# A change to a kernel

A Trainium2 kernel in Tile for eight cores. Each change is traced through the code before it is run; then its result is given, and at the end why.

## The inputs

From the reference program:

~~~python
kernel_name = 'mk_xattn_seq_d2_seqx_r2_b4c051'
~~~

The reference program's inputs, by name, type and shape, before any split over the cores:

~~~text
x: bfloat16 [4, 1024, 512]
ctx_1024: bfloat16 [4, 64, 512]
L0_xattn_Wq_s: bfloat16 [16, 512, 32]
L0_xattn_bq_s: bfloat16 [16, 32]
L0_xattn_Wk_s: bfloat16 [16, 512, 32]
L0_xattn_bk_s: bfloat16 [16, 32]
L0_xattn_Wv_s: bfloat16 [16, 512, 32]
L0_xattn_bv_s: bfloat16 [16, 32]
L0_xattn_W1: bfloat16 [512, 512]
L0_xattn_b1: bfloat16 [512]
L0_xattn_g1: bfloat16 [512]
L0_xattn_be1: bfloat16 [512]
L0_xattn_Wq_c: bfloat16 [16, 512, 32]
L0_xattn_bq_c: bfloat16 [16, 32]
L0_xattn_Wk_c: bfloat16 [16, 512, 32]
L0_xattn_bk_c: bfloat16 [16, 32]
L0_xattn_Wv_c: bfloat16 [16, 512, 32]
L0_xattn_bv_c: bfloat16 [16, 32]
L0_xattn_W2: bfloat16 [512, 512]
L0_xattn_b2: bfloat16 [512]
L0_xattn_g2: bfloat16 [512]
L0_xattn_be2: bfloat16 [512]
L0_xattn_g3: bfloat16 [512]
L0_xattn_be3: bfloat16 [512]
L0_xattn_Wf1: bfloat16 [512, 2048]
L0_xattn_bf1: bfloat16 [2048]
L0_xattn_Wf2: bfloat16 [2048, 512]
L0_xattn_bf2: bfloat16 [512]
L1_xattn_Wt: bfloat16 [512, 512]
L1_xattn_bt: bfloat16 [512]
L1_xattn_Wv: bfloat16 [512, 512]
L1_xattn_bv: bfloat16 [512]
L1_xattn_Wg: bfloat16 [512, 1024]
L1_xattn_bg: bfloat16 [512]
L1_xattn_gamma: bfloat16 [512]
L1_xattn_beta: bfloat16 [512]
~~~

## The kernel

This version passes the check below.

~~~python
import numpy as np
import ml_dtypes
from concourse import mybir, bass
from concourse.libnrt import PhysicalAddress, get_dma_mask_from_physical, logical_to_physical_core_id
F = mybir.ActivationFunctionType
A = mybir.AluOpType
AX = mybir.AxisListType
BF = mybir.dt.bfloat16
F32 = mybir.dt.float32
SC = float(np.sqrt(32.0))
SAFE = 1e30
def input_shard_spec():
    b = (("core_a", "core_b"), None, None)
    return {"x": b, "ctx_1024": b}
def phys_of(arm, rank):
    return logical_to_physical_core_id(arm.logical - arm.logical % 8 + rank, arm.node_id_4, trn_type="TRN2")
def xfer(arm, rank, src, dst, sem, n):
    m = get_dma_mask_from_physical(arm.pa.phys, phys_of(arm, rank))
    es = [e for e in range(16) if m >> e & 1][:n]
    assert len(es) == n
    pa = PhysicalAddress.from_phys(phys_of(arm, rank))
    return bass.RemoteDMATransfer(dma_engine_mask=sum(1 << e for e in es), srcs=[src],
                                  dsts=[bass.Dst(dst, rid=pa.rid, pnc=pa.pnc, write_sem=sem)])
def const_arrays():
    i128 = np.eye(128)
    mask = np.zeros((3, 128, 128))
    for k in range(128):
        mask[0, k, k + 1:] = 1
        mask[1:, k, k:] = 1
    E = np.zeros((128, 4, 32))
    SEL = np.zeros((128, 4, 128))
    SEC = np.zeros((128, 4, 128))
    EC = np.zeros((128, 2, 32))
    for g in range(4):
        E[:, g, g] = 1
        for r in range(4):
            SEL[32 * r + g, g, 32 * r:32 * r + 32] = 1
            SEC[32 * g + r, g, 32 * r:32 * r + 32] = 1
            hp, i = divmod(r, 2)
            EC[64 * i:64 * i + 64, hp, r] = 1
    E[:, 0, 4:] = 1
    EC[:, 0, 4:] = 1
    c2 = np.concatenate([E.reshape(128, -1), SEL.reshape(128, -1), EC.reshape(128, -1), SEC.reshape(128, -1)], 1)
    b = ml_dtypes.bfloat16
    return i128.astype(b), mask.astype(b), c2.astype(b)
def kernel(tc, ins, outs):
    nc = tc.nc
    out = outs[0]
    L0 = lambda n: ins["L0_xattn_" + n]
    L1 = lambda n: ins["L1_xattn_" + n]
    identd, maskd, c2d = [nc.inline_tensor(a, name=n) for a, n in zip(const_arrays(), ("identd", "maskd", "c2d"))]
    with tc.sbuf_pool(name="sb", bufs=1) as sb, tc.psum_pool(name="ps", bufs=1) as pp, \
            nc.allow_non_contiguous_dma("parameter columns"):
        KS = sb.tile([128, 2, 2, 4, 256], BF, name="KS")
        Vb = sb.tile([128, 2, 4, 512], BF, name="Vb")
        A8 = sb.tile([128, 8], F32, name="A8")
        every = sb.tile([128, 8, 4, 512], BF, name="every")
        evM = sb.tile([128, 8, 384], BF, name="evM")
        shared = [evM[:], KS[:, 1], Vb[:, 1], A8[:, 4:8], every[:]]
        with tc.collective(replica_groups=[list(range(8))], shared_outs=shared, sems=10) as cc:
            body(tc, nc, ins, out, L0, L1, identd, maskd, c2d, sb, pp, KS, Vb, A8, every, evM, cc)
def body(tc, nc, ins, out, L0, L1, identd, maskd, c2d, sb, pp, KS, Vb, A8, every, evM, cc):
    V, S, T, G = nc.vector, nc.scalar, nc.tensor, nc.gpsimd
    dma = nc.sync.dma_start
    def st(shape, dt, name, tag=None, bufs=1):
        return sb.tile(shape, dt, name=name, tag=tag or name, bufs=bufs)
    def mmt(shape, dt=F32, tag="mm"):
        return pp.tile(shape, dt, name=tag, tag=tag, bufs={"O": 1, "D": 1, "mm": 2, "s": 4}[tag])
    def mm(o, lhsT, rhs, start, stop):
        T.matmul(o, lhsT=lhsT, rhs=rhs, start=start, stop=stop, skip_group_check=True)
    def send_pair(src, dst, i, n=16):
        for arm in tc.SwitchCoreId([mybir.EngineType.Pool], n=128):
            r = arm.logical % 8
            cc.remote_dma_fused([xfer(arm, r ^ 1, src, dst, cc.sems[i].sem, n)])
        cc.wait_inc(cc.sems[i], n, acquire=[dst])
    S.preload_act_table_set("natural_log_exp_and_others")
    zt = st([128, 512], BF, "zt", "Pc")
    V.memset(zt[:], 0.0)
    eps = st([128, 1], F32, "eps")
    V.memset(eps[:], 1e-5)
    mhalf = st([128, 1], F32, "mhalf")
    V.memset(mhalf[:], -0.5)
    ident = st([128, 128], BF, "ident")
    S.dma_start(out=ident[:], in_=identd[:, :])
    def col4(n, eng):
        a = st([128, 4], BF, n + "b")
        eng.dma_start(out=a[:], in_=L0(n).rearrange("(p j) -> p j", j=4))
        return a
    def wqkv(n, tag, gate=None, eng=nc.sync, parts=1):
        w = st([128, 16, 4, 32], BF, n, tag)
        if gate is not None:
            V.tensor_copy(w[0:1, 0, 0, 0:1], gate)
        k = 16 // parts
        for i in range(parts):
            (eng if i == 0 else nc.sync).dma_start(out=w[:, k * i:k * i + k],
                                                   in_=L0(n)[k * i:k * i + k].rearrange("h (p j) d -> p h j d", j=4))
        return w
    def wfull(ap, n, k, tag=None, gate=None):
        w = st([128, k, ap.shape[1]], BF, n, tag)
        if gate is not None:
            V.tensor_copy(w[0:1, 0, 0:1], gate)
        dma(out=w[:], in_=ap.rearrange("(g p) n -> p g n", p=128))
        return w
    bcr = {}
    def row_bc(n, ap, tag=None):
        bcr[n] = st([128, 512], BF, n + "_bc", tag)
        dma(out=bcr[n][:], in_=ap)
    pid = nc.sync.partition_id()
    xt = st([128, 4, 512], BF, "xt")
    xsrc = ins["x"][0].rearrange("(t p two) c -> two p t c", p=128, two=2)[bass.ds(pid % 2, 1)].rearrange("o p t c -> p (o t) c")
    for t in range(4):
        dma(out=xt[:, t, :], in_=xsrc[:, t, :])
    gb = {n: col4(n, S) for n in ("g1", "be1")}
    Wk = wqkv("Wk_s", "wA", None, S, 2)
    Wq = wqkv("Wq_s", "wC")
    Wv = wqkv("Wv_s", "wB")
    NR = 32
    PR = st([NR, 128], BF, "PR")
    row = 0
    cidx = {}
    for n, src, k in (("bq_s", L0("bq_s").rearrange("h d -> (h d)"), 4), ("bq_c", L0("bq_c").rearrange("h d -> (h d)"), 4),
                      ("bf1", L0("bf1"), 16), ("bv", L1("bv"), 4), ("bt", L1("bt"), 4)):
        dma(out=PR[row:row + k, :], in_=src.rearrange("(g p) -> g p", p=128))
        cidx[n] = row
        row += k
    row_bc("bv_s", L0("bv_s").rearrange("h d -> (h d)").partition_broadcast(128))
    mask = st([128, 2, 128], BF, "mask")
    dma(out=mask[:, 1, :], in_=maskd[bass.ds(pid % 2, 1)].rearrange("o p c -> (o p) c"))
    dma(out=mask[:, 0, :], in_=maskd[2])
    c2 = st([128, 128 + 512 + 64 + 512], BF, "c2")
    dma(out=c2[:], in_=c2d[:, :])
    E_ = [c2[:, 32 * g:32 * g + 32] for g in range(4)]
    SEL = [c2[:, 128 + 128 * g:256 + 128 * g] for g in range(4)]
    EC = [c2[:, 640 + 32 * q:672 + 32 * q] for q in range(2)]
    SEC = [c2[:, 704 + 128 * g:832 + 128 * g] for g in range(4)]
    for n in ("g2", "be2", "g3", "be3"):
        gb[n] = col4(n, nc.sync)
    ctx = st([64, 512], BF, "ctx")
    dma(out=ctx[:], in_=ins["ctx_1024"][0])
    bgr = st([1, 64], BF, "bgr")
    dma(out=bgr[:], in_=L1("bg").rearrange("(r n) -> r n", n=64)[bass.ds(pid, 1)])
    gf = {n: st([128, 4], F32, n + "f") for n in gb}
    KcBD = st([128, 4, 2, 128], BF, "KcBD")
    VcBD = st([128, 4, 2, 128], BF, "VcBD")
    G.memset(KcBD[:], 0.0)
    G.memset(VcBD[:], 0.0)
    onef = st([128, 128], F32, "onef")
    G.memset(onef[:], 1.0)
    one1 = st([1, 128], BF, "one1")
    G.memset(one1[:], 1.0)
    identf = st([128, 128], F32, "identf")
    G.tensor_copy(identf[:], ident[:])
    def stats(src):
        s6 = st([128, 6], F32, "s6", bufs=4)
        mv = st([128, 2], F32, "mv", bufs=6)
        V.bn_stats(s6[:], src)
        V.bn_aggr(mv[:], s6[:])
        return mv
    def rstd_act(mv):
        S.activation(mv[:, 1:2], mv[:, 1:2], F.Ln, bias=eps[:])
        S.activation(mv[:, 1:2], mv[:, 1:2], F.Exp, scale=-0.5)
    def rstd_pool(mv):
        G.tensor_scalar(mv[:, 1:2], mv[:, 1:2], 1e-5, None, op0=A.add)
        G.tensor_tensor(mv[:, 1:2], mv[:, 1:2], mhalf[:], op=A.pow)
    def ln_norm(src, rstd, eng=V):
        mv = stats(src)
        rstd(mv)
        xn = st([128, 512], BF, "xn", bufs=3)
        eng.tensor_scalar(xn[:], src, mv[:, 0:1], mv[:, 1:2], op0=A.subtract, op1=A.mult)
        return xn
    def transpose2(xns, tags=("mm", "mm")):
        pTs = [mmt([128, 2, 256], BF, tag=g) for g in tags]
        for j in range(4):
            for i, xn in enumerate(xns):
                T.transpose(pTs[j // 2][:, j % 2, 128 * i:128 * i + 128], xn[:, j::4], ident[:])
        return pTs
    def gain_T(pTs, n, dst, engs):
        g, be = gf["g" + n], gf["be" + n]
        for j in range(4):
            src = pTs[j // 2][:, j % 2, :]
            if engs[j // 2] == "v":
                V.tensor_scalar(dst[:, j, :], src, g[:, j:j + 1], be[:, j:j + 1], op0=A.mult, op1=A.add)
            else:
                S.activation(dst[:, j, :], src, F.Identity, scale=g[:, j:j + 1], bias=be[:, j:j + 1])
    warm = mmt([128, 512], tag="O")
    for _ in range(14):
        mm(warm[:], zt[:, 0:128], zt[:], True, True)
    for n in ("g1", "be1"):
        S.copy(gf[n][:], gb[n][:])
    xT1 = st([128, 4, 512], BF, "xT1")
    QT = st([128, 4, 512], BF, "QT")
    def heads_T(w, xT, pss):
        for g in range(4):
            for j in range(4):
                for q in range(4):
                    mm(pss[g // 2][32 * q:32 * q + 32, g % 2, :], w[:, 4 * g + q, j, :], xT[:, j, :], j == 0, j == 3)
    def ln1(h):
        xns = [ln_norm(xt[:, 2 * h + i, :], rstd_act) for i in range(2)]
        gain_T(transpose2(xns, ("mm", "D")), "1", xT1[:, :, 256 * h:256 * h + 256], "sv")
    def keys(h, tags):
        pss = [mmt([128, 2, 256], tag=g) for g in tags]
        heads_T(Wk, xT1[:, :, 256 * h:256 * h + 256], pss)
        S.copy(KS[:, 0, h, 0:2, :], pss[0][:])
        V.tensor_copy(KS[:, 0, h, 2:4, :], pss[1][:])
        send_pair(KS[:, 0, h], KS[:, 1, h], h)
    def queries(h, tags):
        pss = [mmt([128, 2, 256], tag=g) for g in tags]
        heads_T(Wq, xT1[:, :, 256 * h:256 * h + 256], pss)
        for g in range(4):
            o = QT[:, g, 256 * h:256 * h + 256]
            if g < 2:
                S.activation(o, pss[0][:, g, :], F.Identity, bias=col("bq_s", g))
            else:
                V.tensor_scalar(o, pss[1][:, g % 2, :], col("bq_s", g), None, op0=A.add)
    def values(h):
        for t in (2 * h, 2 * h + 1):
            ps = mmt([128, 512])
            for j in range(4):
                mm(ps[:], xT1[:, j, 128 * t:128 * t + 128], Wv[:, :, j, :], j == 0, j == 3)
            V.tensor_tensor(Vb[:, 0, t, :], ps[:], bcr["bv_s"][:], op=A.add)
            if t % 2:
                send_pair(Vb[:, 0, 2 * h:2 * h + 2], Vb[:, 1, 2 * h:2 * h + 2], 2 + h)
            yield 1.1, 0
    ln1(0)
    keys(0, ("mm", "s"))
    ln1(1)
    dummy = st([1, 1], F32, "dummy")
    S.activation(dummy[:], xT1[0:1, 0, 256:257], F.Tanh)
    pcol = mmt([128, NR], BF, tag="D")
    T.transpose(pcol[:], PR[:], ident[0:NR, 0:NR])
    cols = st([128, NR], F32, "cols")
    V.tensor_copy(cols[:], pcol[:])
    col = lambda n, k: cols[:, cidx[n] + k:cidx[n] + k + 1]
    colh = st([128, NR], BF, "colh")
    V.tensor_copy(colh[:], cols[:])
    queries(0, ("mm", "s"))
    W = {}
    done = set()
    clk = {"t": 0.0}
    def late_prologue():
        W["1"] = wfull(L0("W1"), "W1", 4, None, KS[0:1, 0, 0, 3, 0:1])
        yield from values(0)
        done.add("v0")
        W["kc"] = wqkv("Wk_c", "Wkc", Vb[0:1, 0, 1, 0:1])
        keys(1, ("mm", "mm"))
        yield 2.2, 0
        W["vc"] = wqkv("Wv_c", "Wvc", KS[0:1, 0, 1, 3, 0:1])
        row_bc("b1", L0("b1")[:].partition_broadcast(128))
        row_bc("bv_c", L0("bv_c").rearrange("h d -> (h d)").partition_broadcast(128))
        row_bc("b2", L0("b2")[:].partition_broadcast(128))
        row_bc("bf2", L0("bf2")[:].partition_broadcast(128))
        yield from values(1)
        queries(1, ("mm", "mm"))
        yield 2.2, 0
        gate = Vb[0:1, 0, 3, 0:1]
        W["qc"] = wqkv("Wq_c", "wB", gate)
        W["2"] = wfull(L0("W2"), "W2", 4, "wA", gate)
        W["vl"] = wfull(L1("Wv"), "Wvl", 4, None, gate)
        W["t"] = wfull(L1("Wt"), "Wt", 4, None, gate)
        W["gs"] = st([64, 512], BF, "Wgs")
        dma(out=W["gs"][:], in_=L1("Wg").rearrange("(r p) c -> r p c", p=64)[bass.ds(pid, 1)].rearrange("o p c -> (o p) c")[:, 0:512])
        W["gv"] = wfull(L1("Wg")[:, 512:1024], "Wgv", 4, "wC", gate)
        W["f1"] = st([128, 4, 2048], BF, "Wf1")
        V.tensor_copy(W["f1"][0:1, 0, 0:1], gate)
        dma(out=W["f1"][:], in_=L0("Wf1").rearrange("(p j) n -> p j n", j=4))
        W["f2"] = wfull(L0("Wf2"), "Wf2", 16, None, gate)
        for t in range(4):
            G.tensor_tensor(R[:, t, :], xt[:, t, :], bcr["b1"][:], op=A.add)
        row_bc("gamma", L1("gamma")[:].partition_broadcast(128), "bv_s_bc")
        row_bc("beta", L1("beta")[:].partition_broadcast(128), "b1_bc")
        done.add("late")
        yield 0, 0
    OT = st([128, 4, 512], BF, "OT")
    fl = st([128, 4], F32, "fl")
    def recip(D, k):
        Rf = st([128, 256], F32, "Rf")
        V.reciprocal(Rf[:], D)
        Rb = st([128, 256], BF, "Rb")
        V.tensor_copy(Rb[:], Rf[:])
        V.tensor_scalar(Rf[:], Rb[:], 1.0 / SAFE, None, op0=A.is_ge)
        V.scalar_tensor_tensor(Rf[:], Rb[:], SAFE, Rf[:], op0=A.is_le, op1=A.mult, accum_out=fl[:, k:k + 1])
        return Rb
    def spread(Rb, Ou, dst, gg, sel):
        B = mmt([128, 2, 256])
        for k in range(2):
            mm(B[:, k, :], sel[2 * gg + k], Rb[:], True, True)
        V.tensor_tensor(dst[:, 2 * gg:2 * gg + 2, :], Ou[:, 2 * gg:2 * gg + 2, :], B[:], op=A.mult)
    heads = {}
    def layout(h, u):
        lay, off = [], 0
        for t in ([0, 1], [2, 3])[u]:
            lo = max(256 * h, 128 * t)
            lay.append((t, lo - 256 * h, 256 * h + 256 - lo, off))
            off += 256 * h + 256 - lo
        return lay, off
    def attn():
        ss = [(0, 0, 0), (1, 0, 0), (0, 1, 0), (2, 0, 0), (1, 1, 0), (3, 0, 0), (2, 1, 0), (3, 1, 0)]
        ss = [(0,) + q for q in ss] + [(1, g, sl, u) for g in range(4) for sl in range(2) for u in range(2)]
        vs = [(0, g, sl, 0) for g in range(4) for sl in range(2)] + ss[8:]
        P, ready, od = {}, {}, {}
        banks = [0.0] * 4
        act = 0.0
        units = [(q, r) for q in ss for r in range(4)]
        def values_of(q):
            h, g, sl, u = q
            lay, _ = layout(h, u)
            p = P.pop(q)
            if h not in od:
                od[h] = (pp.tile([128, 2, 256], F32, name="O", tag="O", bufs=1),
                         pp.tile([128, 256], F32, name="D", tag="D", bufs=1), st([128, 4, 256], BF, "Ou"))
            O, D, Ou = od[h]
            for t, lo, n, of in lay:
                first = t == 0 and sl == 0
                last = sl == 1 and t == 2 * h + 1
                for r in range(4):
                    mm(O[32 * r:32 * r + 32, g % 2, lo:], Vb[:, sl, t, 128 * g + 32 * r:128 * g + 32 * r + 32],
                       p[:, r, of:of + n], first, last)
                for r in range(4):
                    mm(D[32 * r:32 * r + 32, lo:], E_[g], p[:, r, of:of + n], first and g == 0, last and g == 3)
            if last:
                V.tensor_copy(Ou[:, g, :], O[:, g % 2, :])
                if g == 3:
                    heads[h] = (recip(D[:], h), Ou)
                    done.add(f"heads{h}")
        vi = 0
        for k in range(0, len(units), 3):
            grp = units[k:k + 3]
            if any(q[0] == 1 for q, _ in grp):
                yield "late"
            idx = [(k + m) % 4 for m in range(len(grp))]
            at = max(banks[b] for b in idx)
            if at > clk["t"]:
                yield 0, at - clk["t"]
            tiles = []
            for q, r in grp:
                if q not in P:
                    P[q] = st([128, 4, 512], BF, "P", bufs=4)
                tiles.append(pp.tile([128, 512], F32, name="s", tag="s", bufs=4))
            cost = 0.11
            for pc in range(2):
                for (q, r), Sp in zip(grp, tiles):
                    h, g, sl, u = q
                    t, lo, n, of = layout(h, u)[0][pc]
                    mm(Sp[:, of:of + n], KS[32 * r:32 * r + 32, sl, t // 2, g, 128 * (t % 2):128 * (t % 2) + 128],
                       QT[32 * r:32 * r + 32, g, 256 * h + lo:256 * h + lo + n], True, True)
                cost += n * 0.00051
            now = clk["t"] + cost + 0.15
            for (q, r), Sp, b in zip(grp, tiles, idx):
                h, g, sl, u = q
                lay, off = layout(h, u)
                S.activation(P[q][:, r, 0:off], Sp[:, 0:off], F.Exp, scale=SC)
                act = max(act, now) + 0.055 + 0.000835 * off
                banks[b] = act + 0.15
                if r == 3:
                    ready[q] = act + 0.2
                    for t, lo, n, of in lay:
                        if t >= 2 * h:
                            (G if t % 2 and h == 0 else V).tensor_tensor(P[q][:, :, of:of + 128], P[q][:, :, of:of + 128],
                                            mask[:, sl, :].unsqueeze(1).to_broadcast([128, 4, 128]), op=A.mult)
                            ready[q] += 0.5
            yield cost, 0
            while vi < len(vs) and vs[vi] in ready and (ready[vs[vi]] <= clk["t"] or k + 3 >= len(units)):
                if ready[vs[vi]] > clk["t"]:
                    yield 0, ready[vs[vi]] - clk["t"]
                if vi == 0:
                    yield "v0"
                values_of(vs[vi])
                vi += 1
                yield 0.6, 0
    R = st([128, 4, 512], F32, "R")
    def context():
        yield "late"
        ctxT = st([128, 4, 64], BF, "ctxT")
        pT = mmt([128, 4, 64], BF)
        for j in range(4):
            T.transpose(pT[:, j, :], ctx[:, j::4], ident[0:64, 0:64])
        V.tensor_copy(ctxT[:], pT[:])
        for n in ("g2", "be2", "g3", "be3"):
            S.copy(gf[n][:], gb[n][:])
        yield 0.5, 0.5
        ps = mmt([128, 4, 64])
        for g in range(4):
            for j in range(4):
                for q in range(4):
                    mm(ps[32 * q:32 * q + 32, g, :], W["kc"][:, 4 * g + q, j, :], ctxT[:, j, :], j == 0, j == 3)
        for r in range(4):
            V.tensor_copy(KcBD[32 * r:32 * r + 32, :, r // 2, 64 * (r % 2):64 * (r % 2) + 64], ps[32 * r:32 * r + 32])
        yield 0.5, 0.5
        ps = mmt([64, 4, 2, 2, 32])
        for j in range(4):
            mm(ps[:].rearrange("p a b c d -> p (a b c d)"), ctxT[:, j, :], W["vc"][:, :, j, :], j == 0, j == 3)
        for hp in range(2):
            for i in range(2):
                V.tensor_tensor(VcBD[64 * i:64 * i + 64, :, hp, 64 * hp + 32 * i:64 * hp + 32 * i + 32], ps[:, :, hp, i, :],
                                bcr["bv_c"][0:64].rearrange("p (g a b d) -> p g a b d", g=4, a=2, b=2)[:, :, hp, i, :], op=A.add)
        yield 0.5, 0.5
        done.add("context")
    L = {}
    def composite():
        yield "context"
        yield 0, 1.0
        mine = st([128, 384], BF, "mine")
        G.memset(mine[:, 256:384], 0.0)
        pT = mmt([128, 4, 64], BF)
        for k in range(4):
            T.transpose(pT[:, k, :], W["gs"][:, 128 * k:128 * k + 128], ident[0:64, 0:64])
        WgT = st([128, 4, 64], BF, "WgT")
        V.tensor_copy(WgT[:], pT[:])
        yield 0.3, 0.7
        ps = mmt([128, 4, 64])
        for j in range(4):
            for k in range(4):
                mm(ps[:, j, :], W["t"][:, k, j::4], WgT[:, k, :], k == 0, k == 3)
        V.tensor_copy(mine[:, 0:256], ps[:].rearrange("p j c -> p (j c)"))
        yield 0.6, 0
        ps = mmt([1, 64])
        for k in range(4):
            mm(ps[:], colh[:, cidx["bt"] + k:cidx["bt"] + k + 1], WgT[:, k, :], k == 0, False)
        mm(ps[:], one1[:, 0:1], bgr[:], False, True)
        V.tensor_copy(mine[0:1, 256:320], ps[:])
        V.tensor_tensor(mine[0:1, 320:384], ps[:], mine[0:1, 256:320], op=A.subtract)
        cc.remote_dma_broadcast_einops(evM[:], mine[:], remote_sem=cc.sems[9], repeat="R p f -> S p R f")
        cc.wait_inc(cc.sems[9], 16, acquire=[evM[:]])
        done.add("composite")
        yield 0.2, 0
    def vision():
        yield "composite"
        s64 = st([64, 128], BF, "s64")
        G.memset(s64[:], 1.0 / 64)
        ps = mmt([128, 512])
        mm(ps[:], s64[:], ctx[:], True, True)
        pooled = st([128, 512], F32, "pooled")
        V.tensor_copy(pooled[:], ps[:])
        vpc = st([128, 4], F32, "vpc")
        junk = L["junk"] = st([128, 512], BF, "junk")
        yield 0.3, 0.8
        def row_dots(a, b, acc):
            for t in range(4):
                V.tensor_tensor_reduce(out=junk[:], in0=a(t), in1=b, scale=1.0, scalar=0.0, op0=A.mult, op1=A.add,
                                       accum_out=acc[:, t:t + 1])
                yield 0, 1.2
        yield from row_dots(lambda t: W["vl"][:, t, :], pooled[:], vpc)
        V.tensor_tensor(vpc[:], vpc[:], cols[:, cidx["bv"]:cidx["bv"] + 4], op=A.add)
        vph4 = st([128, 4], F32, "vph4")
        V.tensor_scalar(vph4[:], vpc[:], 0.5, None, op0=A.mult)
        vd = tc.dram_tile([512], F32, name="vd")
        dma(out=vd.rearrange("(t p) -> p t", p=128), in_=vph4[:])
        vph = L["vph"] = st([128, 512], F32, "vph")
        dma(out=vph[:], in_=vd[:].partition_broadcast(128))
        vhl = st([128, 8], BF, "vhl")
        V.tensor_copy(vhl[:, 0:4], vpc[:])
        V.tensor_tensor(vhl[:, 4:8], vpc[:], vhl[:, 0:4], op=A.subtract)
        yield 0, 0.8
        ps = mmt([128, 512], tag="s")
        for k in range(8):
            mm(ps[:], vhl[:, k:k + 1].to_broadcast([128, 128]), W["t"][:, k % 4, :], k == 0, k == 7)
        u = L["u"] = st([128, 512], F32, "u")
        S.copy(u[:], ps[:])
        done.add("u")
        yield 2.3, 2.0
        W5 = L["W5"] = st([5, 512], BF, "W5")
        wd = tc.dram_tile([2, 512], BF, name="wd")
        for a in range(2):
            dma(out=W5[3 + a:4 + a, :], in_=evM[0:1, :, 256 + 64 * a:320 + 64 * a])
        wc = st([128, 4], F32, "wc")
        yield from row_dots(lambda t: W["gv"][:, t, :], vph[:], wc)
        V.tensor_scalar(wc[:], wc[:], 2.0, None, op0=A.mult)
        whl = st([128, 2, 4], BF, "whl")
        V.tensor_copy(whl[:, 0, :], wc[:])
        V.tensor_tensor(whl[:, 1, :], wc[:], whl[:, 0, :], op=A.subtract)
        for a in range(2):
            dma(out=wd[a].rearrange("(t p) -> p t", p=128), in_=whl[:, a, :])
        dma(out=W5[0:1, :], in_=wd[0:1, :])
        dma(out=W5[1:3, :], in_=wd[0:2, :])
        yield 0, 0
    xT3 = []
    def post(h):
        tl = (2 * h, 2 * h + 1)
        eng = "v" if h == 0 else "s"
        engs = "vv" if h == 0 else "sv"
        rstd = rstd_pool
        yield f"heads{h}"
        yield 0, 2.0
        Rb, Ou = heads[h]
        for gg in range(2):
            spread(Rb, Ou, OT[:, :, 256 * h:256 * h + 256], gg, SEL)
            yield 0.35, 0
        yield 0, 1.4
        xns = []
        for t in tl:
            ps = mmt([128, 512])
            for g in range(4):
                mm(ps[:], OT[:, g, 128 * t:128 * t + 128], W["1"][:, g, :], g == 0, g == 3)
            V.tensor_tensor(R[:, t, :], ps[:], R[:, t, :], op=A.add)
            xns.append(ln_norm(R[:, t, :], rstd))
            yield 1.1, 0
        yield 0, 3.5
        xT = st([128, 4, 256], BF, "xT", bufs=2)
        gain_T(transpose2(xns), "2", xT, engs)
        for t in tl:
            tc.keep_in_program_order(G.tensor_tensor(R[:, t, :], R[:, t, :], bcr["b2"][:], op=A.add))
        yield 0.7, 1.6
        QcT = st([128, 4, 256], BF, "QcT", "QcT")
        for gg in range(2):
            ps = mmt([128, 2, 256])
            for k in range(2):
                for j in range(4):
                    for q in range(4):
                        mm(ps[32 * q:32 * q + 32, k, :], W["qc"][:, 8 * gg + 4 * k + q, j, :], xT[:, j, :], j == 0, j == 3)
            for k in range(2):
                g = 2 * gg + k
                if eng == "v":
                    V.tensor_scalar(QcT[:, g, :], ps[:, k, :], col("bq_c", g), None, op0=A.add)
                else:
                    S.activation(QcT[:, g, :], ps[:, k, :], F.Identity, bias=col("bq_c", g))
            yield 1.2, 0 if gg == 0 else 0.9
        Pc = st([128, 8, 256], BF, "Pc", "Pc")
        for g in range(4):
            ps = mmt([128, 2, 256])
            for hp in range(2):
                mm(ps[:, hp, :], KcBD[:, g, hp, :], QcT[:, g, :], True, True)
            S.activation(Pc[:, 2 * g:2 * g + 2, :], ps[:], F.Exp, scale=SC)
            if g % 2:
                yield 0.6, 0.9
        D = mmt([128, 256])
        for hp in range(2):
            for g in range(4):
                mm(D[32 * g:32 * g + 32, :], EC[hp], Pc[:, 2 * g + hp, :], hp == 0, hp == 1)
        Rb = recip(D[:], 2 + h)
        done.add(f"cross{h}")
        yield 0.4, 0
        Ou = st([128, 4, 256], BF, "Ou2", "Ou2", 1)
        for gg in range(2):
            ps = mmt([128, 2, 256])
            for k in range(2):
                g = 2 * gg + k
                for hp in range(2):
                    mm(ps[:, k, :], VcBD[:, g, hp, :], Pc[:, 2 * g + hp, :], hp == 0, hp == 1)
            (V.tensor_copy if eng == "v" else S.copy)(Ou[:, 2 * gg:2 * gg + 2, :], ps[:])
            yield 0.6, 0 if gg == 0 else 1.8
        OcT = st([128, 4, 256], BF, "OcT", "QcT")
        for gg in range(2):
            spread(Rb, Ou, OcT, gg, SEC)
        yield 0.6, 1.5
        xns = []
        for i, t in enumerate(tl):
            ps = mmt([128, 512])
            for g in range(4):
                mm(ps[:], OcT[:, g, 128 * i:128 * i + 128], W["2"][:, g, :], g == 0, g == 3)
            V.tensor_tensor(R[:, t, :], ps[:], R[:, t, :], op=A.add)
            xns.append(ln_norm(R[:, t, :], rstd))
            yield 1.1, 0
        yield 0, 3.5
        if h == 0:
            xT3.append(st([128, 2, 4, 256], BF, "xT3", "xT1"))
        gain_T(transpose2(xns), "3", xT3[0][:, h], engs)
        for t in tl:
            tc.keep_in_program_order(G.tensor_tensor(R[:, t, :], R[:, t, :], bcr["bf2"][:], op=A.add))
        done.add(f"post{h}")
        yield 0.7, 1.6
    def ffn(h):
        yield "heads1"
        yield f"post{h}"
        yield 0, 1.6
        tl = (2 * h, 2 * h + 1)
        xT = xT3[0][:, h]
        hTs = [st([128, 4, 512], BF, "P", bufs=4) for _ in range(2)]
        hT = [hTs[m // 8][:].rearrange("p a c -> p (a c)")[:, 256 * (m % 8):256 * (m % 8) + 256] for m in range(16)]
        for mp in range(8):
            ps = mmt([128, 2, 256], tag="s")
            for k in range(2):
                m = 2 * mp + k
                for j in range(4):
                    mm(ps[:, k, :], W["f1"][:, j, 128 * m:128 * m + 128], xT[:, j, :], j == 0, j == 3)
                if k == 0:
                    yield 0.55, 0
            for k in range(2):
                m = 2 * mp + k
                if mp % 2:
                    V.tensor_scalar(hT[m], ps[:, k, :], col("bf1", m), 0.0, op0=A.add, op1=A.max)
                else:
                    S.activation(hT[m], ps[:, k, :], F.Relu, bias=col("bf1", m))
            yield 0.55, 0
        done.add(f"hid{h}")
        for i, t in enumerate(tl):
            ps = mmt([128, 512], tag="s")
            for m in range(16):
                mm(ps[:], hT[m][:, 128 * i:128 * i + 128], W["f2"][:, m, :], m == 0, m == 15)
                if m % 4 == 3:
                    yield 1.05, 0
            V.tensor_tensor(R[:, t, :], ps[:], R[:, t, :], op=A.add)
            done.add(f"x3{t}")
        yield 0, 0
    def agree():
        yield "u"
        for t in range(4):
            yield f"x3{t}"
            V.tensor_tensor_reduce(out=L["junk"][:], in0=R[:, t, :], in1=L["u"][:], scale=1.0, scalar=0.0, op0=A.mult, op1=A.add,
                                   accum_out=A8[:, t:t + 1])
    def guard():
        yield "cross1"
        yield 0, 1.0
        ps = mmt([1, 4], tag="mm")
        mm(ps[:], onef[:, 0:1], fl[:], True, True)
        bad = st([1, 2], F32, "bad")
        V.tensor_reduce(out=bad[:, 0:1], in_=ps[:], op=A.add, axis=AX.X)
        V.tensor_scalar(bad[:, 1:2], bad[:, 0:1], 4.0 * 128 * 256 - 0.5, None, op0=A.is_lt)
        badi = st([1, 1], mybir.dt.int32, "badi")
        V.tensor_copy(badi[:], bad[:, 1:2])
        L["flag"] = nc.values_load(badi[0:1, 0:1], min_val=0, max_val=1)
        yield 0, 0
    Z = {}
    def gate_pre(t):
        yield f"x3{t}"
        yield "hid1"
        yield 0, 0.8
        xn = st([128, 512], BF, "xn", bufs=3)
        V.tensor_copy(xn[:], R[:, t, :])
        yield 0, 0.6
        pT = mmt([128, 4, 128], BF, tag="s")
        for j in range(4):
            T.transpose(pT[:, j, :], xn[:, j::4], ident[:])
        xT = st([128, 4, 128], BF, "xTg", "xT", 2)
        S.copy(xT[:], pT[:])
        yield 0.35, 0.8
        if t not in Z:
            Z[t] = mmt([128, 512], tag=("O", "D", "mm", "mm")[t])
        ps = Z[t]
        for j in range(4):
            mm(ps[:], xT[:, j, :], evM[:, :, 64 * j:64 * j + 64], j == 0, False)
        yield 1.1, 0
    def guarded():
        ds = bass.ds
        loop = lambda n: tc.For_i(0, n, hint_engines=())
        s0, s1, so = [mmt([128, 512], tag="s") for _ in range(3)]
        sT = mmt([128, 8, 128], BF, "s")
        b1 = st([128, 512], BF, "gb1", "xn", 3)
        dma(out=b1[:], in_=L0("b1")[:].partition_broadcast(128))
        xn, xT = [st([128, 512], BF, n, "xn", 3) for n in ("gxn", "gxT")]
        x4 = xT[:].rearrange("p (j c) -> p j c", j=4)
        s6, mv, v = st([128, 6], F32, "gs6", "s6", 4), st([128, 2], F32, "gmv", "mv", 6), st([128, 6], F32, "gv", "s6", 4)
        sel, v16 = st([128, 4], F32, "gsel"), st([128, 16], F32, "gv16")
        MX = st([128, 2, 896], BF, "gMX", "Pc")
        sc = st([128, 2, 512], F32, "gsc", "P", 4)
        Kr, p = [st([128, 2, 512], BF, n, "xT", 2) for n in ("gKr", "gp")]
        pt = st([128, 8, 128], BF, "gpt", "Ou")
        Rt = st([128, 512], F32, "gRt", "Ou2")
        oq = st([128, 2, 4, 128], BF, "goq", "QcT")
        row = st([128, 512], BF, "grow", "Rf")
        w1k = st([128, 4, 128], BF, "gw", "Wgs")
        Vh = st([128, 2, 4, 32], BF, "gVh", "Rb")
        q2 = st([128, 2, 128], BF, "gq2")
        Q, hT = q2[:, 0], q2[:, 1]
        V.tensor_reduce(out=sel[:], in_=identf[:].rearrange("p (a b) -> p a b", b=32), op=A.add, axis=AX.X)
        G.memset(MX[:, :, 0:384], 0.0)
        G.memset(MX[:, :, 512:896], -1e30)
        for sl in range(2):
            T.transpose(sT[:, sl, :], mask[:, sl, :], ident[:])
        V.tensor_scalar(MX[:, :, 384:512], sT[:, 0:2, :], -1.0, 1e30, op0=A.add, op1=A.mult)
        def transposed(src, k, dst):
            for a in range(k):
                T.transpose(sT[:, a, :], src(a), ident[:])
            if dst is not None:
                S.copy(dst, sT[:, 0:k, :])
        def ln_T(n):
            V.bn_stats(s6[:], Rt[:])
            V.bn_aggr(mv[:], s6[:])
            rstd_pool(mv)
            V.tensor_scalar(xn[:], Rt[:], mv[:, 0:1], mv[:, 1:2], op0=A.subtract, op1=A.mult)
            transposed(lambda j: xn[:, j::4], 4, None)
            tmp = sc[:, 0, :].rearrange("p (j c) -> p j c", j=4)
            for o, c, dst, src in ((A.mult, "g", tmp, sT[:, 0:4, :]), (A.add, "be", x4, tmp)):
                V.tensor_tensor(dst, src, gf[c + n][:].unsqueeze(2).to_broadcast([128, 4, 128]), op=o)
        def product(ps, lhs, rhs, k):
            for g in range(k):
                mm(ps, lhs(g), rhs(g), g == 0, g == k - 1)
        def add_product(lhs, w):
            product(so[:], lhs, lambda g: w[:, g, :], 4)
            V.tensor_tensor(Rt[:], so[:], Rt[:], op=A.add)
        with loop(4) as t:
            with loop(4) as g:
                with loop(4) as r:
                    V.tensor_scalar(Kr[:].rearrange("p a (b c) -> p a b c", c=256), KS[:, :, :, ds(g, 1), :].rearrange(
                        "p a b o c -> p a b (o c)"), sel[:, ds(r, 1)], None, op0=A.mult)
                    S.copy(Q, QT[:, ds(g, 1), ds(t * 128, 128)].rearrange("p o c -> p (o c)"))
                    S.copy(Vh[:], Vb[:, :, :, ds(g * 128 + r * 32, 32)])
                    for sl, ps in enumerate((s0, s1)):
                        mm(ps[:], Q, Kr[:, sl, :], True, True)
                        V.tensor_tensor(sc[:, sl, :], ps[:], MX[:, sl, ds((t * -1 + 3) * 128, 512)], op=A.add)
                    V.tensor_reduce(out=v[:, 0:1], in_=sc[:], op=A.max, axis=AX.XY)
                    V.tensor_scalar(v[:, 1:2], v[:, 0:1], -SC, None, op0=A.mult)
                    S.activation(sc[:], sc[:], F.Exp, scale=SC, bias=v[:, 1:2], accum_out=v[:, 2:3])
                    V.reciprocal(v[:, 3:4], v[:, 2:3])
                    V.tensor_scalar(p[:], sc[:], v[:, 3:4], None, op0=A.mult)
                    transposed(lambda k: p[:, k // 4, 128 * (k % 4):128 * (k % 4) + 128], 8, pt[:])
                    product(so[:, 0:32], lambda k: pt[:, k, :], lambda k: Vh[:, k // 4, k % 4, :], 8)
                    S.copy(row[:, ds(g * 128 + r * 32, 32)], so[:, 0:32])
            V.tensor_tensor(Rt[:], xt[:, ds(t, 1), :].rearrange("p o c -> p (o c)"), b1[:], op=A.add)
            transposed(lambda k: row[:, 128 * k:128 * k + 128], 4, oq[:, 0])
            add_product(lambda k: oq[:, 0, k, :], W["1"])
            ln_T("2")
            V.tensor_tensor(Rt[:], Rt[:], bcr["b2"][:], op=A.add)
            product(s0[:], lambda j: x4[:, j, :], lambda j: W["qc"][:, :, j, :], 4)
            S.copy(row[:], s0[:])
            transposed(lambda k: row[:, 128 * k:128 * k + 128], 4, None)
            V.tensor_tensor(oq[:, 1], sT[:, 0:4, :], cols[:, cidx["bq_c"]:cidx["bq_c"] + 4].unsqueeze(2).to_broadcast([128, 4, 128]),
                            op=A.add)
            for gg, ps in enumerate((s0, s1)):
                for k in range(2):
                    mm(ps[:, 256 * k:256 * k + 256], oq[:, 1, 2 * gg + k, :], KcBD[:, 2 * gg + k].rearrange("p a b -> p (a b)"),
                       True, True)
                S.copy(sc[:, gg, :], ps[:])
            sc2 = sc[:].rearrange("p a (h k) -> p (a h) k", k=64)
            bc = v16[:].unsqueeze(2).to_broadcast([128, 16, 64])
            V.tensor_reduce(out=v16[:], in_=sc2, op=A.max, axis=AX.X)
            V.tensor_tensor(sc2, sc2, bc, op=A.subtract)
            S.activation(sc[:], sc[:], F.Exp, scale=SC)
            V.tensor_reduce(out=v16[:], in_=sc2, op=A.add, axis=AX.X)
            V.reciprocal(v16[:], v16[:])
            V.tensor_tensor(p[:].rearrange("p a (h k) -> p (a h) k", k=64), sc2, bc, op=A.mult)
            transposed(lambda k: p[:, k // 4, 128 * (k % 4):128 * (k % 4) + 128], 8, pt[:])
            for g in range(4):
                product(s0[:, 128 * g:128 * g + 128], lambda hp: VcBD[:, g, hp, :], lambda hp: pt[:, 2 * g + hp, :], 2)
            S.copy(oq[:, 0], s0[:].rearrange("p (g c) -> p g c", g=4))
            add_product(lambda k: oq[:, 0, k, :], W["2"])
            ln_T("3")
            V.tensor_tensor(Rt[:], Rt[:], bcr["bf2"][:], op=A.add)
            with loop(16) as m:
                G.tensor_copy(w1k[:], W["f1"][:, :, ds(m * 128, 128)])
                product(s0[:, 0:128], lambda j: w1k[:, j, :], lambda j: x4[:, j, :], 4)
                V.tensor_scalar(hT, s0[:, 0:128], cols[:, ds(m + cidx["bf1"], 1)], 0.0, op0=A.add, op1=A.max)
                mm(so[:], hT, W["f2"][:, ds(m, 1), :].rearrange("p o c -> p (o c)"), True, True)
                V.tensor_tensor(Rt[:], so[:], Rt[:], op=A.add)
            V.tensor_copy(R[:, ds(t, 1), :].rearrange("p o c -> p (o c)"), Rt[:])
            V.tensor_tensor_reduce(out=L["junk"][:], in0=Rt[:], in1=L["u"][:], scale=1.0, scalar=0.0, op0=A.mult, op1=A.add,
                                   accum_out=v[:, 0:1])
            V.tensor_copy(A8[:, ds(t, 1)], v[:, 0:1])
        for t in range(3):
            V.tensor_copy(xn[:], R[:, t, :])
            transposed(lambda j: xn[:, j::4], 4, x4)
            for j in range(4):
                mm(Z[t][:], x4[:, j, :], evM[:, :, 64 * j:64 * j + 64], j == 0, False)
    def run(streams):
        t, state = clk["t"], [[g, 0.0, None] for g in streams]
        while state:
            free = [q for q in state if q[2] is None or q[2] in done]
            assert free, [q[2] for q in state]
            q = next((q for q in free if q[1] <= t), None) or min(free, key=lambda q: q[1])
            t = clk["t"] = max(t, q[1])
            q[2] = None
            x = next(q[0], None)
            if x is None:
                state.remove(q)
            elif isinstance(x, str):
                q[2] = x
            else:
                t += x[0]
                q[1] = t + x[1]
    def chain(*gs):
        for g in gs:
            yield from g
    run([chain(post(0), post(1)), attn(), chain(late_prologue(), context()),
         chain(gate_pre(0), gate_pre(1), gate_pre(2)), agree(), guard(), chain(composite(), vision()), chain(ffn(0), ffn(1))])
    with tc.If(L["flag"] != 0):
        guarded()
    send_pair(A8[:, 0:4], A8[:, 4:8], 4, 4)
    with tc.high_priority(40):
        mx = st([128, 1], F32, "mx")
        V.tensor_reduce(out=mx[:], in_=A8[:], op=A.max, axis=AX.X)
        pt = mmt([128, 512], tag="s")
        p5 = mmt([5, 512], tag="s")[:]
        p1, p2, p3 = pt[0:1, 0:128], pt[:, 128:129], pt[:, 129:130]
        mm(p1, mx[:], identf[:], True, True)
        m1 = st([1, 1], F32, "m1")
        V.tensor_reduce(out=m1[:], in_=p1, op=A.max, axis=AX.X)
        mm(p2, onef[0:1, :], m1[:], True, True)
        m2 = st([128, 1], F32, "m2")
        V.tensor_scalar(m2[:], p2, -2.0, None, op0=A.mult)
        e8 = st([128, 8], F32, "e8")
        es = st([128, 1], F32, "es")
        S.activation(e8[:], A8[:], F.Exp, scale=2.0, bias=m2[:], accum_out=es[:])
        mm(p3, onef[:], es[:], True, True)
        ri = st([128, 1], F32, "ri")
        V.reciprocal(ri[:], p3)
        rc = st([128, 4], F32, "rc")
        V.tensor_scalar(rc[:], e8[:, 0:4], ri[:], None, op0=A.mult)
        r5 = st([128, 4, 5], BF, "r5")
        V.memset(r5[:], 1.0)
        V.tensor_copy(r5[:, :, 0], rc[:])
        V.tensor_tensor(r5[:, :, 1], rc[:], r5[:, :, 0], op=A.subtract)
        V.tensor_copy(r5[:, :, 2], rc[:])
        for t in range(4):
            mm(p5[:, 128 * t:128 * t + 128], r5[:, t, :], ident[:], True, True)
        r5T = st([5, 4, 128], BF, "r5T")
        V.tensor_copy(r5T[:].rearrange("k t c -> k (t c)"), p5)
    run([gate_pre(3)])
    zz = st([128, 2, 512], F32, "zz", "xt")
    fins = st([128, 4, 512], BF, "fins", "xT1")
    for t in range(4):
        mm(Z[t][:], r5T[:, t, :], L["W5"][:], False, True)
        z = zz[:, t % 2]
        S.activation(z, Z[t][:], F.Tanh, scale=0.5)
        V.scalar_tensor_tensor(z, z, 1.0, L["vph"][:], op0=A.add, op1=A.mult)
        V.scalar_tensor_tensor(R[:, t, :], z, rc[:, t:t + 1], R[:, t, :], op0=A.mult, op1=A.add)
        mv = stats(R[:, t, :])
        rstd_pool(mv)
        V.scalar_tensor_tensor(R[:, t, :], R[:, t, :], mv[:, 0:1], bcr["gamma"][:], op0=A.subtract, op1=A.mult)
        fin = fins[:, t]
        S.activation(fin, R[:, t, :], F.Copy, scale=mv[:, 1:2])
        V.tensor_tensor(fin, fin, bcr["beta"][:], op=A.add)
        for arm in tc.SwitchCoreId([mybir.EngineType.Pool], n=256):
            r = arm.logical % 8
            n = 16 if r < 4 else 8
            cc.remote_dma_fused([xfer(arm, 0, fin, every[:, r, t, :], cc.sems[5 + t].sem, n)])
            if r == 0:
                cc.wait_inc(cc.sems[5 + t], 16 * 4 + 8 * 4, acquire=[every[:, :, t, :]])
        ov = out.rearrange("b (t p two) c -> p t two b c", p=128, two=2)
        for c in range(2):
            dma(out=ov[:, t, c], in_=every[:, c::2, t, :], cond=pid == 0)
~~~

## The check

Each version is built for the chip and then run in the instruction-level simulator with its race detector on. The run must end, and the outputs must be finite and agree with the reference within bounds. A version can fail by a data race, a semaphore race, a deadlock, NaN or inf, wrong values, a read of memory that it has not written, or a refusal by the build. The simulator fills memory that was never written with NaN and refuses most reads of bytes that still belong to an earlier tile. Tile gives a tile its slot at its first write; tiles of one tag take their slots in the order in which the code first writes them, while other ready work may be reordered; a deadlock over slots is found when the kernel is built. The race detector takes semaphore waits and drains, with what follows from them, as order. Queue order serves between TensorE's matmuls and transposes, except in the row-tile case below; on another engine it does not order a compute instruction's write after an earlier compute instruction's read, whatever the distance. It also counts as data races, when nothing orders them, two engines on one PSUM bank and 32-partition quadrant, reads included; two matmuls from different row tiles of one tiling mode into one bank and quadrant; and two Pool instructions in which different Q7 cores both read or both write the same 16 partitions, the cores being counted from each operand's start partition. A wait on an engine's compute instruction covers its earlier compute instructions. Most reads of SBUF or PSUM bytes last written under another tensor's name are refused, padding included.

## Change 1, to the kernel above

~~~diff
--- before.py
+++ after.py
@@ -8,7 +8,8 @@
 BF = mybir.dt.bfloat16
 F32 = mybir.dt.float32
 SC = float(np.sqrt(32.0))
-SAFE = 1e30
+SHIFT = 30.0
+RLO, RHI = 1e-30, 1e9
 def input_shard_spec():
     b = (("core_a", "core_b"), None, None)
     return {"x": b, "ctx_1024": b}
@@ -78,6 +79,8 @@
     V.memset(zt[:], 0.0)
     eps = st([128, 1], F32, "eps")
     V.memset(eps[:], 1e-5)
+    shift = st([128, 1], F32, "shift")
+    V.memset(shift[:], -SHIFT)
     mhalf = st([128, 1], F32, "mhalf")
     V.memset(mhalf[:], -0.5)
     ident = st([128, 128], BF, "ident")
@@ -277,8 +280,8 @@
         V.reciprocal(Rf[:], D)
         Rb = st([128, 256], BF, "Rb")
         V.tensor_copy(Rb[:], Rf[:])
-        V.tensor_scalar(Rf[:], Rb[:], 1.0 / SAFE, None, op0=A.is_ge)
-        V.scalar_tensor_tensor(Rf[:], Rb[:], SAFE, Rf[:], op0=A.is_le, op1=A.mult, accum_out=fl[:, k:k + 1])
+        V.tensor_scalar(Rf[:], Rb[:], RLO, None, op0=A.is_ge)
+        V.scalar_tensor_tensor(Rf[:], Rb[:], RHI, Rf[:], op0=A.is_le, op1=A.mult, accum_out=fl[:, k:k + 1])
         return Rb
     def spread(Rb, Ou, dst, gg, sel):
         B = mmt([128, 2, 256])
@@ -348,7 +351,7 @@
             for (q, r), Sp, b in zip(grp, tiles, idx):
                 h, g, sl, u = q
                 lay, off = layout(h, u)
-                S.activation(P[q][:, r, 0:off], Sp[:, 0:off], F.Exp, scale=SC)
+                S.activation(P[q][:, r, 0:off], Sp[:, 0:off], F.Exp, scale=SC, bias=shift[:])
                 act = max(act, now) + 0.055 + 0.000835 * off
                 banks[b] = act + 0.15
                 if r == 3:
@@ -519,7 +522,7 @@
             ps = mmt([128, 2, 256])
             for hp in range(2):
                 mm(ps[:, hp, :], KcBD[:, g, hp, :], QcT[:, g, :], True, True)
-            S.activation(Pc[:, 2 * g:2 * g + 2, :], ps[:], F.Exp, scale=SC)
+            S.activation(Pc[:, 2 * g:2 * g + 2, :], ps[:], F.Exp, scale=SC, bias=shift[:])
             if g % 2:
                 yield 0.6, 0.9
         D = mmt([128, 256])
~~~

### Trace

1. The diff, hunk by hunk.
- Constants: `SAFE` goes; `SHIFT = 30.0` and `RLO, RHI = 1e-30, 1e9` come.
- `body`: a new tile `shift`, [128,1] F32, its own tag, one buffer, memset to -30 by Vector.
- `recip`: the two comparisons take `RLO` and `RHI`; tiles `Rf`, `Rb`, `fl` are as before.
- `attn`: the Exp from PSUM tag "s" into `P` gains `bias=shift[:]`.
- `post`: the Exp from PSUM tag "mm" into `Pc` gains the same bias.
No semaphore, bank, index or loop count is altered.

2. Names. Does any line still use `SAFE`? Its two uses stood in `recip`, and both lines are replaced. `guarded` uses `SC` and the literals `1e30`, `-1e30`. `shift` is bound in `body` before `attn` and `post` are called and nothing rebinds it. No NameError follows.

3. Legality and first write of the bias. `V.memset(shift[:], -SHIFT)` fills all 128 partitions, under that name, before any generator runs. Both Exp outputs start at partition 0 with 128 partitions, so a [128,1] bias matches. ScalarE reads bias from SBUF and input from PSUM; the Trainium skill's ScalarE page gives func(scale*in+bias), with bias as a per-partition pointer. So the value is exp(SC*s - 30). The Vector write and Scalar reads are ordered by Tile's semaphores; nobody writes `shift` again, so no later write races with a read.

4. Space, rounded per partition in bytes. Shared tiles: 8192+8192+32+32768+6144 = 55328. `Pc` and wA, wB, wC, Wkc, Wvc, W1, Wvl, Wt: 9*4096 = 36864, giving 92192. Wgs 1024, Wf1 and Wf2 32768: 125984. xt 4096, PR 256, five row broadcasts 5120, mask 512, c2 2432, ctx 1024: 139424. KcBD, VcBD 4096, identities and onef 1280, xn 3072: 147872. xT1, QT, OT 12288, Rf and Rb 1536, R 8192, P 16384, Ou 2048: 188320. ctxT, mine, WgT 1792, pooled, junk, vph, u, W5 8192, xT 4096, QcT and Ou2 4096, r5T 1024: 207520. Small tiles, padded to 32, add about 3 KB: near 210500. The limit is about 208 KiB = 212992. The new tile adds 32. It fits by this sum.

5. Does the shift cancel? In `attn`, numerator `O` and denominator `D` both use the same `p`, so e^-30 is a common factor; `spread` multiplies by `Rb` = 1/D. In `post`, `D` from `EC` and `ps` from `VcBD` share `Pc`. Both numerator and denominator come from shifted values, so the quotient is unchanged. bf16 has fp32's exponent range, so e^-30 = 9.4e-14 keeps its relative precision. Masking multiplies by 0 or 1 after the Exp and is unaffected by the shift.

6. Does the guard now trip? `Rb <= 1e9` demands D >= 1e-9, that is sum of exp(SC*s) >= 1e-9 * 1.07e13 = 1.07e4, or a logit near 9.3 when a single key counts. On an even core, slot 1 uses `maskd[0]`, strict, and slot 0 uses `maskd[2]`, inclusive; query 0 sees exactly key 0. Its logit must reach 9.3 on all 16 heads. For logits spread around zero that fails, so `fl` counts fewer than 256 in some partition, `bad` falls below 4*128*256 - 0.5, and `L["flag"]` becomes 1. The old upper bound 1e30 allowed a logit down to about -69. So the change very likely sends some cores into `guarded()`. The score scale of the drawn inputs is left out. The question becomes whether `guarded` gives the right result.

7. `guarded`, self-attention. MX is zero in 0:384, the mask in 384:512, -1e30 in 512:896. The slice starts at (3-t)*128: t=0 gives start 384, diagonal block then all masked; t=1 gives 256, one open block of keys; t=3 gives 0, three open blocks and the diagonal. `(mask - 1)*1e30` is 0 or -1e30 after the transpose to [query, key]. The maximum over both slots is subtracted, using `bias=v[:, 1:2]`, without `shift`. Row 0 of an even core keeps its one key in slot 0, so the sum is at least 1. `sel[:, r]` is one on partitions 32r..32r+31, so `Kr` isolates head 4g+r, and `Vh` takes columns 128g+32r. Right.

8. `guarded`, the rest. Rt restarts from `xt` and b1 reloaded into its own tile, because "b1_bc" now holds beta. `xt` is still live, as `zz` takes its slot only later. `bcr["b2"]` and `bcr["bf2"]` are never replaced. Cross attention: block 2g+hp of `pt` holds two heads of 64 keys, matching `VcBD[:, g, hp]`, and a row-wise maximum per head comes off first. The FFN covers m = 0..15. R[:, t], A8[:, t] and Z[0..2] are rewritten; each Z restarts with `j == 0`, which clears the bank's bits. Z[3] is first written after the If. The outputs come from repaired data.

9. Slots in `guarded`. b1, gxn, gxT take the three "xn" buffers; Kr and p the two "xT" buffers; s0, s1, so, sT the four "s" banks. MX needs 3584 bytes of the 4096 of "Pc"; oq 2048 of "QcT"; row 1024 of "Rf"; Vh 512 of "Rb". These are compiled whether or not the flag is set, and the diff leaves them alone, so no slot cycle is new.

10. Inf on the way? Could D be 0 before the guard? A lone key needs an unshifted logit under about -57 for exp to leave the normal range. The wide old band points to logits well inside that, but the inputs are unseen. If it happened, `Rb` would be inf, `SEL` times inf would spread NaN through R before the fallback rewrites it; `is_le` yields 0 there and the flag still fires. On the upper side the shift moves overflow from 88 to 118, which helps. This stays a possibility only.

11. Waiting between cores. If an even core runs `guarded` and its partner does not, the partner waits in `send_pair(A8[:, 0:4], A8[:, 4:8], 4, 4)`. The send is after the If on both, so both arrive. A partner's early write lands in A8[:, 4:8], while `guarded` writes A8[:, t], t = 0..3: disjoint. No collective stands inside the If, so divergent flags leave no count short. Extra time is paid, and no deadlock is found.

12. Weighing. The build-facing part is a one-column bias, written before use. The riskiest new access is the Exp's read of `shift`, closed by `V.memset(shift[:], -SHIFT)`. The riskiest consequence is the tight `RHI`, which probably diverts cores into the slow path; steps 7 and 8 find it correct, since it subtracts its own maxima. Residual risk is an underflowed denominator or a hidden flaw in `guarded`. The forecast is a pass, perhaps slower.

Verdict before the run: it passes the check (chance of passing: 77 in 100).

### Result

The version passed the check.

## Why change 1 passed

A near version produced NaN or inf:

~~~text
concourse.bass_interp.WorkerFailure: Worker process crashed during simulation: 1 (exit code 1), 2 (exit code 1), 3 (exit code 1), 4 (exit code 1), 5 (exit code 1), 6 (exit code 1), 7 (exit code 1), 8 (exit code 1)
Worker 1 raised bass_rust.NonfiniteError: dt.float32@s_535_set:[[512, 128], [1, 384]]_acted has 20837 nonfinite elements, 42.39298502604167%
(The other workers' errors are in this exception's `raised`, and on stderr.)
~~~

From that version to this one:

~~~diff
--- before.py
+++ after.py
@@ -9,5 +9,6 @@
 F32 = mybir.dt.float32
 SC = float(np.sqrt(32.0))
-SAFE = 1e30
+SHIFT = 30.0
+RLO, RHI = 1e-30, 1e9
 def input_shard_spec():
     b = (("core_a", "core_b"), None, None)
@@ -79,4 +80,6 @@
     eps = st([128, 1], F32, "eps")
     V.memset(eps[:], 1e-5)
+    shift = st([128, 1], F32, "shift")
+    V.memset(shift[:], -SHIFT)
     mhalf = st([128, 1], F32, "mhalf")
     V.memset(mhalf[:], -0.5)
@@ -278,6 +281,6 @@
         Rb = st([128, 256], BF, "Rb")
         V.tensor_copy(Rb[:], Rf[:])
-        V.tensor_scalar(Rf[:], Rb[:], 1.0 / SAFE, None, op0=A.is_ge)
-        V.scalar_tensor_tensor(Rf[:], Rb[:], SAFE, Rf[:], op0=A.is_le, op1=A.mult, accum_out=fl[:, k:k + 1])
+        V.tensor_scalar(Rf[:], Rb[:], RLO, None, op0=A.is_ge)
+        V.scalar_tensor_tensor(Rf[:], Rb[:], RHI, Rf[:], op0=A.is_le, op1=A.mult, accum_out=fl[:, k:k + 1])
         return Rb
     def spread(Rb, Ou, dst, gg, sel):
@@ -349,5 +352,5 @@
                 h, g, sl, u = q
                 lay, off = layout(h, u)
-                S.activation(P[q][:, r, 0:off], Sp[:, 0:off], F.Exp, scale=SC * 60)
+                S.activation(P[q][:, r, 0:off], Sp[:, 0:off], F.Exp, scale=SC, bias=shift[:])
                 act = max(act, now) + 0.055 + 0.000835 * off
                 banks[b] = act + 0.15
@@ -520,5 +523,5 @@
             for hp in range(2):
                 mm(ps[:, hp, :], KcBD[:, g, hp, :], QcT[:, g, :], True, True)
-            S.activation(Pc[:, 2 * g:2 * g + 2, :], ps[:], F.Exp, scale=SC * 60)
+            S.activation(Pc[:, 2 * g:2 * g + 2, :], ps[:], F.Exp, scale=SC, bias=shift[:])
             if g % 2:
                 yield 0.6, 0.9
~~~

The change could most easily have broken in two places: the softmax quotient and the fallback guard. The quotient survives because numerator and denominator read the same shifted tile: `O` and `D` both take `p`, and in `post` both the `EC` and the `VcBD` products take `Pc`. A common factor exp(-30) cancels in `spread`, and bf16 keeps relative precision there. The bias is written in full by `V.memset(shift[:], -SHIFT)` before either Exp.

The tighter `RHI` can set the flag more often, but `guarded()` subtracts its own maxima and rebuilds R, A8 and Z[0] to Z[2], so either branch gives valid data.

The near version has `scale=SC * 60` in those two Exps. Its message reports 20837 nonfinite elements of a [128, 384] activation result from a tag "s" tile. That is the attention Exp into `P`: `layout` gives 384 columns for the first half's units and for the second half's `u = 1`, and no other activation reads that width from an "s" tile. The factor 60 pushes scores past fp32's exponent limit near 88.7, and the run stops on the nonfinite value before the fallback can replace it. Here `scale=SC, bias=shift[:]` keeps the scale and lowers every exponent by 30. The rule, exp overflowing fp32, is arithmetic; that a nonfinite value ends the run comes from the message.

On a chip. No chip run of this version is shown, and a pass in the simulator leaves that open.

The trace in hindsight. Step 5, with steps 7 and 8 for the fallback, decided it. Step 6 goes too far: "So the change very likely sends some cores into `guarded()`" rests on left-out inputs; the code shows only that D must reach about 1e-9, and the pass does not tell which branch ran. Step 10's "the wide old band points to logits well inside that" is likewise a guess. Its picture of NaN in R that the fallback later rewrites does not fit this check either: the message shows that a nonfinite activation result ends the run. Step 4's total is an estimate, but the build settles that it fits. The pass settles step 10's doubt for these inputs: no zero denominator led to a nonfinite value. Step 11's count holds: `send_pair` stands after the If. Its "the partner waits in `send_pair(A8[:, 0:4], A8[:, 4:8], 4, 4)`" is wrong: `cc.wait_inc` as called there only declares the coming count and holds no engine, and what waits is a later access to `A8[:, 4:8]`, such as the max into `mx`.

To carry over. When a constant shift enters a softmax's exponent, check that numerator and denominator read the same shifted tile, that the exponent stays in range for the drawn scores, and that a fallback reached by changed guard bounds is itself correct.
